# A change to a kernel

A Trainium2 kernel in Tile for eight cores. Each change is traced through the code before it is run; then its result is given, and at the end why.

## The inputs

From the reference program:

~~~python
kernel_name = 'mk_flamingo_gated_d1_seqx_r4_3b7e6b'
~~~

The reference program's inputs, by name, type and shape, before any split over the cores:

~~~text
x: bfloat16 [32, 112, 256]
ctx_1024: bfloat16 [32, 375, 256]
g_xattn: bfloat16 [1]
g_ffn: bfloat16 [1]
L0_xattn_Wq: bfloat16 [256, 256]
L0_xattn_bq: bfloat16 [256]
L0_xattn_Wk: bfloat16 [256, 256]
L0_xattn_bk: bfloat16 [256]
L0_xattn_Wv: bfloat16 [256, 256]
L0_xattn_bv: bfloat16 [256]
L0_xattn_Wo: bfloat16 [256, 256]
L0_xattn_bo: bfloat16 [256]
L0_ffn_w_router: bfloat16 [8, 256]
L0_ffn_w1: bfloat16 [8, 256, 352]
L0_ffn_w2: bfloat16 [8, 352, 256]
L0_ffn_w3: bfloat16 [8, 256, 352]
~~~

## The kernel

This version passes the check below.

~~~python
from concourse import bass, mybir
from concourse.kernels.custom_comms.operand import get_peer_info
from concourse.libnrt import PhysicalAddress, logical_to_physical_core_id
from concourse.bass_primitives import MemoryType
F32 = mybir.dt.float32
BF = mybir.dt.bfloat16
F16 = mybir.dt.float16
I32 = mybir.dt.int32
AF = mybir.ActivationFunctionType
OP = mybir.AluOpType
ET = mybir.EngineType
NB, T, D, KT, KP = 4, 112, 256, 3, 125
E, H = 8, 352
NC = E * H // 128
LAG = 3
def input_shard_spec():
    c = ("core_a", "core_b", "hbm")
    return {"x": (c, None, None), "ctx_1024": (c, None, None)}
def kernel(tc, ins, outs):
    nc = tc.nc
    x, ctx, out = ins["x"], ins["ctx_1024"], outs[0]
    p = "L0_xattn_"
    with (
        tc.sbuf_pool(name="const", bufs=1) as cst,
        tc.sbuf_pool(name="big", bufs=1) as big,
        tc.sbuf_pool(name="work", bufs=2) as wk,
        tc.sbuf_pool(name="small", bufs=4) as sw,
        tc.sbuf_pool(name="hidden", bufs=LAG + 2) as hp,
        tc.sbuf_pool(name="fallback", bufs=1) as fb,
        tc.tile_pool(name="dram", bufs=1, space=MemoryType.DRAM) as dr,
        tc.psum_pool(name="psS", bufs=2) as psS,
        tc.psum_pool(name="psO", bufs=1) as psO,
        tc.psum_pool(name="psM", bufs=3) as psM,
        tc.manual_schedule(engines={ET.PE, ET.Activation, ET.DVE, ET.Pool, ET.SP}),
    ):
        x_sb = big.tile([T, NB, D], BF, name="x_sb")
        ctx_sb = [big.tile([KP, KT, D], BF, name=f"ctx_sb{b}") for b in range(NB)]
        W = {n: cst.tile([128, 2, D], BF, name=n) for n in ("Wk", "Wq", "Wv", "Wo")}
        rows = cst.tile([1, 3, D], BF, name="rows")
        grow = cst.tile([1, 2], BF, name="grow")
        wr_sb = cst.tile([E, D], BF, name="wr_sb")
        w1 = cst.tile([128, 2, E * H], BF, name="w1")
        w3 = cst.tile([128, 2, E * H], BF, name="w3")
        w2 = cst.tile([128, NC, D], BF, name="w2")
        def load_w(q, n):
            q.dma_start(out=W[n][:], in_=ins[p + n].rearrange("(k p) c -> p k c", p=128))
        def load_ctx(q, b):
            q.dma_start(out=ctx_sb[b][:], in_=ctx[b].rearrange("(p k) d -> p k d", k=KT))
        def load_row(q, dst, n):
            q.dma_start(out=dst, in_=ins[n].rearrange("(o c) -> o c", o=1))
        load_ctx(nc.sync, 0)
        nc.scalar.dma_start(out=x_sb[:, 0], in_=x[0])
        load_w(nc.sync, "Wk")
        load_row(nc.scalar, rows[:, 0], p + "bq")
        load_w(nc.scalar, "Wq")
        load_w(nc.sync, "Wv")
        nc.sync.dma_start(out=x_sb[:, 1:], in_=x[1:].rearrange("b t d -> t b d"))
        load_ctx(nc.sync, 1)
        load_row(nc.sync, grow[:, 0:1], "g_xattn")
        load_row(nc.sync, grow[:, 1:2], "g_ffn")
        load_row(nc.sync, rows[:, 1], p + "bv")
        load_row(nc.sync, rows[:, 2], p + "bo")
        load_w(nc.sync, "Wo")
        nc.sync.dma_start(out=wr_sb[:], in_=ins["L0_ffn_w_router"][:, :])
        load_ctx(nc.sync, 2)
        load_ctx(nc.sync, 3)
        for e0 in range(0, E, 2):
            es = slice(e0, e0 + 2)
            for w, n in ((w1, "L0_ffn_w1"), (w3, "L0_ffn_w3")):
                for k in range(2):
                    nc.sync.dma_start(out=w[:, k, e0 * H:(e0 + 2) * H].rearrange("p (e h) -> p e h", e=2),
                                      in_=ins[n][es, k * 128:(k + 1) * 128].rearrange("e p h -> p e h"))
            if e0 % 4 == 0:
                c0 = e0 // 4 * (NC // 2)
                nc.sync.dma_start(out=w2[:, c0:c0 + NC // 2],
                                  in_=ins["L0_ffn_w2"][e0:e0 + 4].rearrange("e h d -> (e h) d").rearrange("(c p) d -> p c d", p=128))
        idb = cst.tile([128, 128], BF, name="idb")
        nc.gpsimd.memset(idb[:], 0.0)
        nc.gpsimd.affine_select(out=idb[:], in_=idb[:], compare_op=OP.not_equal, fill=1.0, base=0,
                                pattern=[[-1, 128]], channel_multiplier=1)
        pi = cst.tile([128, 1], I32, name="pi")
        nc.gpsimd.iota(pi[:], pattern=[[0, 1]], base=0, channel_multiplier=1)
        onesb = cst.tile([1, 128], BF, name="onesb")
        nc.vector.memset(onesb[:], 1.0)
        onesh = cst.tile([1, T], F16, name="onesh")
        nc.vector.memset(onesh[:], 1.0)
        mhalf = cst.tile([T, NB], F32, name="mhalf")
        nc.vector.memset(mhalf[:], -0.5)
        zb = cst.tile([128, 128], BF, name="zb")
        nc.vector.memset(zb[:], 0.0)
        ebase = cst.tile([T, E], F32, name="ebase")
        nc.vector.memset(ebase[:], 2.718281828459045)
        warm = cst.tile([T, 2], F32, name="warm")
        nc.scalar.activation(warm[:], mhalf[:, :2], AF.Exp)
        ctxT = big.tile([128, 2, NB, KT, 128], BF, name="ctxT")
        nc.vector.memset(ctxT[:, :, :, :, KP:], 0.0)
        idh = cst.tile([128, 128], F16, name="idh")
        nc.vector.tensor_copy(idh[:], idb[:])
        nc.vector.tensor_scalar(pi[:], pi[:], 4, 7, OP.arith_shift_right, OP.bitwise_and)
        msk = cst.tile([128, 8], F32, name="msk")
        for v in range(8):
            nc.vector.tensor_scalar(msk[:, v:v + 1], pi[:], float(v), 0.25, OP.is_equal, OP.mult)
        mk8 = cst.tile([128, 8, T], F16, name="mk8")
        nc.vector.tensor_copy(mk8[:], msk[:].unsqueeze(2).broadcast_to([128, 8, T]))
        kT = big.tile([128, 2, NB, KT, 128], BF, name="kT")
        V = big.tile([128, NB, KT, 16, 17], BF, name="V")
        qm = big.tile([128, NB, 2, 8, T], F16, name="qm")
        P = [[big.tile([128, 16 * T + 16], BF, name=f"P{i}{k}") for k in range(KT)] for i in range(2)]
        ssum = big.tile([T, NB, 16], F32, name="ssum")
        bad = cst.tile([1, 1], I32, name="bad")
        onesc = cst.tile([T, 128], BF, name="onesc")
        nc.gpsimd.memset(onesc[:], 1.0)
        xfb = big.tile([T, NB, D], F16, name="xfb")
        gT = big.tile([E, NB, T], BF, name="gT")
        GB = big.tile([128, NB, E, T], BF, name="GB")
        gD = [dr.tile([E, T], BF, name=f"gD{b}") for b in range(NB)]
        xb = big.tile([T, NB, D], F32, name="xb")
        x1 = big.tile([T, NB, D], F32, name="x1")
        xfT = big.tile([128, 2, NB, T], F16, name="xfT")
        wrT = cst.tile([128, 2, E], BF, name="wrT")
        mine = [big.tile([T, D], BF, name=f"mine{b}") for b in range(NB)]
        cols = cst.tile([128, 2], F32, name="cols")
        tg = cst.tile([128, 2], F32, name="tg")
        live = {}
        def ln_stats(src, tag):
            st = wk.tile([T, 6], F32, name="st" + tag)
            mv = wk.tile([T, 2], F32, name="mv" + tag)
            nc.vector.bn_stats(st[:], src)
            nc.vector.bn_aggr(mv[:], st[:])
            rs = wk.tile([T, 1], F32, name="rs" + tag)
            nc.gpsimd.tensor_scalar(rs[:], mv[:, 1:2], 1e-5, None, OP.add)
            nc.gpsimd.tensor_tensor(rs[:], rs[:], mhalf[:, :1], OP.pow)
            return mv, rs
        def ln_apply(eng, dst, src, mv, rs):
            eng.tensor_scalar(dst, src, mv[:, 0:1], rs[:, 0:1], OP.subtract, OP.mult)
        def q_ln(b):
            live["ln1", b] = ln_stats(x_sb[:, b], "a")
        def q_apply(b):
            mv, rs = live["ln1", b]
            xn = wk.tile([T, D], F16, name="xn")
            ln_apply(nc.vector, xn[:], x_sb[:, b], mv, rs)
            live["xn", b] = xn
        def q_tr(b):
            xp = psM.tile([128, 2, T], F16, name="m")
            for k in range(2):
                nc.tensor.transpose(xp[:, k], live["xn", b][:, k * 128:(k + 1) * 128], idh[:T, :T])
            xnT = wk.tile([128, 2, T], F16, name="xnT")
            nc.vector.tensor_copy(xnT[:], xp[:])
            live["xnT", b] = xnT
        def q_proj(b, gs, act=False):
            qp = psM.tile([128, 2, T], F32, name="m")
            q = wk.tile([128, 2, T], F16, name="q")
            for g in gs:
                for k in range(2):
                    nc.tensor.matmul(qp[:, g], lhsT=W["Wq"][:, k, g * 128:(g + 1) * 128], rhs=live["xnT", b][:, k],
                                     start=k == 0 and g == gs[0], stop=k == 1, skip_group_check=True)
            for g in gs:
                if act:
                    nc.scalar.activation(q[:, g], qp[:, g], AF.Identity, bias=cols[:, g:g + 1])
                else:
                    nc.vector.tensor_scalar(q[:, g], qp[:, g], cols[:, g:g + 1], None, OP.add)
            for g in gs:
                (nc.gpsimd if b and g else nc.vector).tensor_tensor(qm[:, b, g], q[:, g].unsqueeze(1).broadcast_to([128, 8, T]), mk8[:], OP.mult)
        def ctx_tr(b, k, act=False):
            cp = psM.tile([128, KT, 128], BF, name="m")
            for t in range(KT):
                nc.tensor.transpose(cp[:, t, :KP], ctx_sb[b][:, t, k * 128:(k + 1) * 128], idb[:KP, :KP])
            if act:
                nc.scalar.activation(ctxT[:, k, b, :, :KP], cp[:, :, :KP], AF.Copy)
            else:
                nc.vector.tensor_copy(ctxT[:, k, b, :, :KP], cp[:, :, :KP])
        def k_proj(b, g, act=False):
            kp = psM.tile([128, KT, 128], F32, name="m")
            for k in range(2):
                nc.tensor.matmul(kp[:], lhsT=W["Wk"][:, k, g * 128:(g + 1) * 128], rhs=ctxT[:, k, b], start=k == 0, stop=k == 1)
            if act:
                nc.scalar.activation(kT[:, g, b], kp[:], AF.Copy)
            else:
                nc.vector.tensor_copy(kT[:, g, b], kp[:])
        def v_proj(b, t):
            vp = psM.tile([128, 16, 16], F32, name="m")
            for k in range(2):
                nc.tensor.matmul(vp[:], lhsT=ctxT[:, k, b, t], rhs=W["Wv"][:, k], start=k == 0, stop=k == 1)
            nc.scalar.activation(V[:, b, t, :, :16], vp[:], AF.Copy)
        def scores(b, t, g):
            s = psS.tile([128, 2, 512], F32, name="s")
            for r in range(2):
                nc.tensor.matmul(s[:, r, :4 * T], lhsT=kT[:, g, b, t], rhs=qm[:, b, g, r * 4:r * 4 + 4], start=True, stop=True)
            nc.scalar.activation(
                P[b % 2][t][:, g * 8 * T:(g + 1) * 8 * T].rearrange("p (r c) -> p r c", r=2),
                s[:, :, :4 * T], AF.Exp)
        def av(b, t):
            if t == 0:
                live["o", b] = psO.tile([128, 16, 17], F32, name="o")
            o = live["o", b]
            for h in range(16):
                nc.tensor.matmul(o[:, h], lhsT=P[b % 2][t][:KP, h * T:h * T + 128], rhs=V[:KP, b, t, h],
                                 start=(t == 0 and h == 0), stop=t == KT - 1, skip_group_check=True)
            if t == KT - 1:
                rs = sw.tile([T, 16, 1], F32, name="rs")
                nc.vector.tensor_copy(ssum[:, b], o[:T, :, 16])
                nc.vector.reciprocal(rs[:], ssum[:, b].unsqueeze(2))
                on = wk.tile([T, 16, 16], F16, name="on")
                nc.vector.tensor_tensor(on[:], o[:T, :, :16], rs[:].broadcast_to([T, 16, 16]), OP.mult)
                live["on", b] = on
        def o_tr(b):
            onf = live["on", b][:].rearrange("p h d -> p (h d)")
            op = psM.tile([128, 2, T], F16, name="m")
            for k in range(2):
                nc.tensor.transpose(op[:, k], onf[:, k * 128:(k + 1) * 128], idh[:T, :T])
            oT = wk.tile([128, 2, T], F16, name="oT")
            if b == NB - 1:
                nc.scalar.activation(oT[:], op[:], AF.Copy)
            else:
                nc.vector.tensor_copy(oT[:], op[:])
            live["oT", b] = oT
        def o_proj(b):
            oT = live["oT", b]
            ap = psM.tile([T, D], F32, name="m")
            for k in range(2):
                nc.tensor.matmul(ap[:], lhsT=oT[:, k], rhs=W["Wo"][:, k], start=k == 0, stop=k == 1)
            nc.vector.scalar_tensor_tensor(x1[:, b], ap[:], tg[:T, 0:1], xb[:, b], OP.mult, OP.add)
            live["ln2", b] = ln_stats(x1[:, b], "b")
        def xf_apply(b):
            ln_apply(nc.vector, xfb[:, b], x1[:, b], *live["ln2", b])
        def xf_tr(b):
            fp = psM.tile([128, 2, T], F16, name="m")
            for k in range(2):
                nc.tensor.transpose(fp[:, k], xfb[:, b, k * 128:(k + 1) * 128], idh[:T, :T])
            if b > 1:
                nc.scalar.activation(xfT[:, :, b], fp[:], AF.Copy)
            else:
                nc.vector.tensor_copy(xfT[:, :, b], fp[:])
        def router(b):
            lp = psM.tile([T, E], F32, name="m")
            for k in range(2):
                nc.tensor.matmul(lp[:], lhsT=xfT[:, k, b], rhs=wrT[:, k], start=k == 0, stop=k == 1)
            l = sw.tile([T, E], F32, name="l")
            nc.vector.tensor_copy(l[:], lp[:])
            m8 = sw.tile([T, 8], F32, name="m8")
            nc.vector.max(m8[:], l[:])
            ex = sw.tile([T, E], F32, name="ex")
            nc.vector.tensor_scalar(ex[:], l[:], m8[:, 0:1], None, OP.subtract)
            sm = sw.tile([T, 1], F32, name="sm")
            live["r", b] = l, m8, ex, sm
        def soft(b):
            _, _, ex, sm = live["r", b]
            if b < 2:
                nc.scalar.activation(ex[:], ex[:], AF.Exp, accum_out=sm[:])
            else:
                nc.gpsimd.tensor_tensor(ex[:], ebase[:], ex[:], OP.pow)
        def gates(b):
            l, m8, ex, sm = live["r", b]
            if b > 1:
                nc.vector.reduce_sum(sm[:], ex[:], axis=mybir.AxisListType.X)
            nc.vector.reciprocal(sm[:], sm[:])
            nc.vector.scalar_tensor_tensor(ex[:], l[:], m8[:, 1:2], ex[:], OP.is_ge, OP.mult)
            g = sw.tile([T, E], BF, name="g")
            nc.vector.tensor_scalar(g[:], ex[:], sm[:], tg[:T, 1:2], OP.mult, OP.mult)
            live["g", b] = g
        def spread(b):
            gp = psM.tile([E, T], BF, name="m")
            nc.tensor.transpose(gp[:], live["g", b][:], idb[:T, :T])
            nc.vector.tensor_copy(gT[:, b], gp[:])
            nc.sync.dma_start(out=gD[b][:], in_=gT[:, b])
            nc.sync.dma_start(out=GB[:, b], in_=gD[b][:].unsqueeze(0).broadcast_to([128, E, T]))
        def check_sums(b0, b1):
            n = (b1 - b0) * 16
            src = ssum[:, b0:b1].rearrange("p b h -> p (b h)")
            cl = sw.tile([T, n], F32, name=f"cl{b0}")
            nc.vector.tensor_scalar(cl[:], src, 1e25, 1e-15, OP.min, OP.max)
            nc.vector.tensor_tensor(live["off"][:, b0 * 16:b1 * 16], cl[:], src, OP.not_equal)
        def check_count():
            cp = psM.tile([1, NB * 16], F32, name="m")
            nc.tensor.matmul(cp[:], lhsT=onesc[:, :1], rhs=live["off"][:], start=True, stop=True)
            nc.vector.reduce_max(bad[:], cp[:], axis=mybir.AxisListType.X)
        def check_load():
            live["bad"] = nc.values_load(bad[:], min_val=0, max_val=128)
        def exact_attention():
            on = live["on", NB - 1]
            onf = on[:].rearrange("p h d -> p (h d)")
            with tc.For_i(0, NB, 1) as b:
                with tc.For_i(0, 2, 1) as g:
                    kc = fb.tile([128, 1, 1, KT, KP], BF, name="kc")
                    nc.vector.tensor_copy(kc[:], kT[:, bass.ds(g, 1), bass.ds(b, 1), :, :KP])
                    with tc.For_i(0, 8, 1) as v:
                        qc = fb.tile([128, 1, 1, 1, T], F16, name="qc")
                        nc.vector.tensor_copy(qc[:], qm[:, bass.ds(b, 1), bass.ds(g, 1), bass.ds(v, 1)])
                        h = g * 8 + v
                        vh = fb.tile([KP, 1, KT, 1, 17], BF, name="vh")
                        nc.vector.tensor_copy(vh[:], V[:KP, bass.ds(b, 1), :, bass.ds(h, 1)])
                        sp = psM.tile([T, KT, KP], F32, name="m")
                        nc.tensor.matmul(sp[:], lhsT=qc[:, 0, 0, 0], rhs=kc[:, 0, 0], start=True, stop=True)
                        mx = fb.tile([T, 1], F32, name="mx")
                        nc.vector.reduce_max(mx[:], sp[:].rearrange("p k c -> p (k c)"), axis=mybir.AxisListType.X)
                        nc.vector.tensor_scalar(mx[:], mx[:], -1.0, None, OP.mult)
                        pe = fb.tile([T, KT, KP], BF, name="pe")
                        nc.scalar.activation(pe[:], sp[:], AF.Exp, bias=mx[:])
                        tp = psM.tile([KP, KT, 128], BF, name="m")
                        for t in range(KT):
                            nc.tensor.transpose(tp[:, t, :T], pe[:, t], idb[:T, :T])
                        pT = fb.tile([KP, KT, T], BF, name="pT")
                        nc.vector.tensor_copy(pT[:], tp[:, :, :T])
                        op = psM.tile([T, 17], F32, name="m")
                        for t in range(KT):
                            nc.tensor.matmul(op[:], lhsT=pT[:, t], rhs=vh[:, 0, t, 0], start=t == 0, stop=t == KT - 1)
                        rc = fb.tile([T, 1], F32, name="rc")
                        nc.vector.reciprocal(rc[:], op[:, 16:17])
                        nc.vector.tensor_scalar(on[:, bass.ds(h, 1)], op[:, :16].unsqueeze(1), rc[:], None, OP.mult)
                op = psM.tile([128, 2, T], F16, name="m")
                for k in range(2):
                    nc.tensor.transpose(op[:, k], onf[:, k * 128:(k + 1) * 128], idh[:T, :T])
                oT = fb.tile([128, 2, T], F16, name="oT")
                nc.vector.tensor_copy(oT[:], op[:])
                ap = psM.tile([T, D], F32, name="m")
                for k in range(2):
                    nc.tensor.matmul(ap[:], lhsT=oT[:, k], rhs=W["Wo"][:, k], start=k == 0, stop=k == 1)
                xr = fb.tile([T, 1, D], F32, name="xr")
                nc.vector.scalar_tensor_tensor(xr[:, 0], ap[:], tg[:T, 0:1], xb[:, bass.ds(b, 1)][:, 0], OP.mult, OP.add)
                nc.vector.tensor_copy(x1[:, bass.ds(b, 1)], xr[:])
                st = fb.tile([T, 6], F32, name="st")
                mv = fb.tile([T, 2], F32, name="mv")
                nc.vector.bn_stats(st[:], xr[:, 0])
                nc.vector.bn_aggr(mv[:], st[:])
                rs = fb.tile([T, 1], F32, name="rs")
                nc.gpsimd.tensor_scalar(rs[:], mv[:, 1:2], 1e-5, None, OP.add)
                nc.gpsimd.tensor_tensor(rs[:], rs[:], mhalf[:, :1], OP.pow)
                xf = fb.tile([T, 1, D], F16, name="xf")
                ln_apply(nc.vector, xf[:, 0], xr[:, 0], mv, rs)
                nc.vector.tensor_copy(xfb[:, bass.ds(b, 1)], xf[:])
                fp = psM.tile([128, 2, T], F16, name="m")
                for k in range(2):
                    nc.tensor.transpose(fp[:, k], xf[:, 0, k * 128:(k + 1) * 128], idh[:T, :T])
                fT = fb.tile([128, 2, 1, T], F16, name="fT")
                nc.vector.tensor_copy(fT[:, :, 0], fp[:])
                nc.vector.tensor_copy(xfT[:, :, bass.ds(b, 1)], fT[:])
                lp = psM.tile([T, E], F32, name="m")
                for k in range(2):
                    nc.tensor.matmul(lp[:], lhsT=fT[:, k, 0], rhs=wrT[:, k], start=k == 0, stop=k == 1)
                l = fb.tile([T, E], F32, name="l")
                nc.vector.tensor_copy(l[:], lp[:])
                m8 = fb.tile([T, 8], F32, name="m8")
                nc.vector.max(m8[:], l[:])
                ex = fb.tile([T, E], F32, name="ex")
                nc.vector.tensor_scalar(ex[:], l[:], m8[:, 0:1], None, OP.subtract)
                nc.gpsimd.tensor_tensor(ex[:], ebase[:], ex[:], OP.pow)
                sm = fb.tile([T, 1], F32, name="sm")
                nc.vector.reduce_sum(sm[:], ex[:], axis=mybir.AxisListType.X)
                nc.vector.reciprocal(sm[:], sm[:])
                nc.vector.scalar_tensor_tensor(ex[:], l[:], m8[:, 1:2], ex[:], OP.is_ge, OP.mult)
                ge = fb.tile([T, E], F32, name="ge")
                nc.vector.tensor_scalar(ge[:], ex[:], sm[:], tg[:T, 1:2], OP.mult, OP.mult)
                gd = fb.tile([T, E, T], BF, name="gd")
                nc.vector.tensor_tensor(gd[:], idb[:T, :T].unsqueeze(1).broadcast_to([T, E, T]),
                                        ge[:].unsqueeze(2).broadcast_to([T, E, T]), OP.mult)
                for i in range(2):
                    gp = psM.tile([128, 1, E // 2, T], F32, name="m")
                    nc.tensor.matmul(gp[:, 0], lhsT=onesc[:], rhs=gd[:, i * 4:i * 4 + 4], start=True, stop=True)
                    nc.vector.tensor_copy(GB[:, bass.ds(b, 1), i * 4:i * 4 + 4], gp[:])
        wp = psS.tile([128, 2, 512], F32, name="s")
        for i in range(24):
            nc.tensor.matmul(wp[:, 0, :128], lhsT=zb[:], rhs=zb[:], start=True, stop=True)
        q_ln(0)
        for i in range(2):
            for k in range(KT):
                nc.gpsimd.memset(P[i][k][:, 16 * T:], 0.0)
        nc.gpsimd.memset(V[:, :, :, :, 16:17], 1.0)
        ctx_tr(0, 0)
        ctx_tr(0, 1, act=True)
        q_apply(0)
        cp = psO.tile([128, 2], F32, name="o")
        for i in range(2):
            nc.tensor.matmul(cp[:, i:i + 1], lhsT=rows[:, 0, i * 128:(i + 1) * 128], rhs=onesb[:, :1],
                             start=i == 0, stop=True, skip_group_check=True)
        nc.vector.tensor_copy(cols[:], cp[:])
        q_tr(0)
        k_proj(0, 0, act=True)
        q_proj(0, (0,), act=True)
        k_proj(0, 1, act=True)
        q_proj(0, (1,), act=False)
        def once(i):
            if i == 4:
                gp = psM.tile([128, 2], F32, name="m")
                nc.tensor.matmul(gp[:], lhsT=onesb[:], rhs=grow[:], start=True, stop=True)
                nc.scalar.activation(tg[:], gp[:], AF.Tanh)
            elif i == 5:
                bvc = psM.tile([128, 2], F32, name="m")
                for k in range(2):
                    nc.tensor.matmul(bvc[:, k:k + 1], lhsT=rows[:, 1, k * 128:(k + 1) * 128], rhs=onesb[:, :1],
                                     start=k == 0, stop=True, skip_group_check=True)
                bvs = cst.tile([128, 2], BF, name="bvs")
                nc.vector.tensor_copy(bvs[:], bvc[:])
                live["bvs"] = bvs
            elif i == 6:
                bvs = live["bvs"]
                bp = psM.tile([1, D], F32, name="m")
                for k in range(2):
                    nc.tensor.matmul(bp[:], lhsT=bvs[:, k:k + 1], rhs=W["Wo"][:, k], start=k == 0, stop=k == 1)
                brow = cst.tile([1, D], F16, name="brow")
                nc.vector.tensor_tensor(brow[:], bp[:], rows[:, 2], OP.add)
                live["brow"] = brow
            elif i == 7:
                bb = psM.tile([T, D], F32, name="m")
                nc.tensor.matmul(bb[:], lhsT=onesh[:], rhs=live["brow"][:], start=True, stop=True)
                bbs = cst.tile([T, D], F32, name="bbs")
                nc.vector.tensor_scalar(bbs[:], bb[:], tg[:T, 0:1], None, OP.mult)
                live["bbs"] = bbs
            elif i == 8:
                wrp = psM.tile([128, 2, E], BF, name="m")
                for k in range(2):
                    nc.tensor.transpose(wrp[:, k], wr_sb[:, k * 128:(k + 1) * 128], idb[:E, :E])
                nc.vector.tensor_copy(wrT[:], wrp[:])
            if i in (8, 9, 14, 20):
                b = (8, 9, 14, 20).index(i)
                nc.gpsimd.tensor_tensor(xb[:, b], live["bbs"][:], x_sb[:, b], OP.add)
        def slot(b, j):
            nxt, prev, old = b + 1 < NB, b > 0, b > 1
            n, q, r = b + 1, b - 1, b - 2
            table = {
                0: [(nxt, lambda: q_ln(n)), (nxt, lambda: ctx_tr(n, 0))],
                1: [(nxt, lambda: q_apply(n)), (nxt, lambda: ctx_tr(n, 1)), (old, lambda: xf_tr(r))],
                2: [(nxt, lambda: q_tr(n)), (nxt, lambda: k_proj(n, 0)), (old, lambda: router(r)), (prev, lambda: o_tr(q))],
                3: [(nxt, lambda: q_proj(n, (0, 1))), (old, lambda: soft(r))],
                4: [(prev, lambda: o_proj(q)), (nxt, lambda: k_proj(n, 1)), (old, lambda: gates(r))],
                5: [(prev, lambda: xf_apply(q)), (old, lambda: spread(r))],
            }
            return [f for on, f in table[j] if on]
        for b in range(NB):
            for j in range(6):
                scores(b, j // 2, j % 2)
                if j < 3:
                    v_proj(b, j)
                if j in (1, 3, 5) and (b or j > 1):
                    av(*((b - 1, 2) if j == 1 else (b, j // 2 - 1)))
                for f in slot(b, j):
                    f()
                once(6 * b + j)
        def up(ps, w, c, rhs, start):
            for k in range(2):
                nc.tensor.matmul(ps, lhsT=w[:, k, c * 128:(c + 1) * 128], rhs=rhs[:, k], start=start and k == 0, stop=k == 1, skip_group_check=True)
        def pair_mm(c, bs, s):
            n = len(bs) * T
            rhs = xfT[:, :, bs[0]:bs[0] + len(bs)]
            for i, ps in enumerate(s):
                up(ps[:, :n], w1, c + i, rhs, True)
                up(ps[:, n:2 * n], w3, c + i, rhs, False)
        def banks():
            s = psS.tile([128, 2, 512], F32, name="s")
            return s, [s[:, 0], s[:, 1]]
        def pair_act(s):
            n = 2 * T
            sl = sw.tile([128, 2, n], BF, name="sla")
            h3 = sw.tile([128, 2, n], BF, name="h3")
            hs = hp.tile([128, 2, n], BF, name="hsa")
            nc.scalar.activation(sl[:], s[:, :, :n], AF.Silu)
            nc.scalar.activation(h3[:], s[:, :, n:2 * n], AF.Copy)
            nc.vector.tensor_tensor(hs[:], h3[:], sl[:], OP.mult)
            return hs
        def single(c, b):
            s = psS.tile([128, 2, 512], F32, name="s")
            for i, w in enumerate((w1, w3)):
                for m in range(3):
                    up(s[:, i, m * T:(m + 1) * T], w, c + m, xfT[:, :, b], m == 0)
            sl = sw.tile([128, 3 * T], BF, name="slb")
            h3 = sw.tile([128, 3 * T], BF, name="h3b")
            hs = hp.tile([128, 3, T], BF, name="hsb")
            nc.scalar.activation(sl[:], s[:, 0, :3 * T], AF.Silu)
            nc.scalar.activation(h3[:], s[:, 1, :3 * T], AF.Copy)
            nc.vector.tensor_tensor(hs[:].rearrange("p m t -> p (m t)"), h3[:], sl[:], OP.mult)
            return hs
        def owners(c):
            got = []
            for q in range(4):
                e = (c * 128 + q * 32) // H
                if got and got[-1][2] == e and got[-1][0] in (0, 64):
                    got[-1][1] = q * 32 + 32
                else:
                    got.append([q * 32, q * 32 + 32, e])
            return got
        def gating(job, hs):
            c, bs = job
            b0, nb = (bs, 1) if isinstance(bs, int) else (bs[0], len(bs))
            width = 3 if nb == 1 else 2
            todo = {}
            for i in range(width):
                for lo, hi, e in owners(c + i):
                    todo.setdefault((lo, hi), []).append((i, e))
            if width == 2 and len(todo) > 1:
                todo = {}
                cuts = sorted({v for i in range(2) for lo, hi, _ in owners(c + i) for v in (lo, hi)})
                for lo, hi in zip(cuts, cuts[1:]):
                    todo[lo, hi] = [(i, ((c + i) * 128 + lo) // H) for i in range(2)]
            for (lo, hi), parts in todo.items():
                while parts:
                    i, e = parts[0]
                    m = 1
                    while m < len(parts) and parts[m] == (i + m, e):
                        m += 1
                    pr = slice(lo, hi)
                    dst = hs[pr, i:i + m].rearrange("p m (b t) -> p m b t", b=nb)
                    g = GB[pr, b0:b0 + nb, e].unsqueeze(1).broadcast_to([hi - lo, m, nb, T])
                    nc.vector.tensor_tensor(dst, dst, g, OP.mult)
                    parts = parts[m:]
        def down(y, c, lhs, first, last):
            nc.tensor.matmul(y, lhsT=lhs, rhs=w2[:, c], start=first, stop=last, skip_group_check=True)
        jobs = [(c, [0, 1]) for c in range(0, NC, 2)] + [(c, [2, 3]) for c in range(0, NC - 6, 2)]
        jobs += [(c, b) for b in (2, 3) for c in (NC - 6, NC - 3)]
        done = []
        y = {}
        def flush(j):
            c, bs = jobs[j]
            hs = done[j]
            if j == 0:
                yy = psO.tile([T, 2, D], F32, name="o")
                y[0], y[1] = yy[:, 0], yy[:, 1]
            elif c == 0:
                y[2], y[3] = [psM.tile([T, D], F32, name="m")[:] for _ in range(2)]
            if isinstance(bs, int):
                for i in range(3):
                    down(y[bs], c + i, hs[:, i], False, c + i == NC - 1)
            else:
                for i in range(2):
                    for k, b in enumerate(bs):
                        down(y[b], c + i, hs[:, i, k * T:(k + 1) * T], c + i == 0 and b != 1, c + i == NC - 1)
            if c + (3 if isinstance(bs, int) else 2) == NC:
                for b in ([bs] if isinstance(bs, int) else bs):
                    nc.vector.tensor_tensor(mine[b][:], y[b], x1[:, b], OP.add)
        def pair_again(j):
            for i in range(2):
                s = psM.tile([128, 512], F32, name="m")
                pair_mm(jobs[j][0] + i, jobs[j][1], [s])
                sl = fb.tile([128, 2 * T], BF, name="sla")
                nc.scalar.activation(sl[:], s[:, :2 * T], AF.Silu)
                nc.vector.tensor_tensor(done[j][:, i], s[:, 2 * T:4 * T], sl[:], OP.mult)
        off = sw.tile([T, NB * 16], BF, name="off")
        live["off"] = off
        check_sums(0, 3)
        av(3, 2)
        check_sums(3, 4)
        tail = {0: [check_count], 1: [check_load], 3: [lambda: xf_tr(2), lambda: o_tr(3)],
                4: [lambda: router(2), lambda: soft(2), lambda: o_proj(3)], 5: [lambda: xf_apply(3)], 6: [lambda: gates(2), lambda: xf_tr(3)],
                7: [lambda: router(3), lambda: soft(3)], 8: [lambda: spread(2)], 9: [lambda: gates(3)], 10: [lambda: spread(3)]}
        for i, (a, bs) in enumerate(jobs):
            if isinstance(bs, int):
                gating(jobs[i - 2], done[i - 2])
                done.append(single(a, bs))
            else:
                s, halves = banks()
                pair_mm(a, bs, halves)
                if i == LAG:
                    with tc.If(live["bad"] != 0, preferred_fallthrough_block=False):
                        exact_attention()
                        for k in range(LAG):
                            pair_again(k)
                            if k < LAG - 2:
                                gating(jobs[k], done[k])
                        pair_mm(a, bs, halves)
                if i > 1:
                    gating(jobs[i - 2], done[i - 2])
                done.append(pair_act(s))
            for f in tail.get(i, ()):
                f()
            if i >= LAG:
                flush(i - LAG)
        n = len(jobs)
        gating(jobs[n - 2], done[n - 2])
        flush(n - 3)
        gating(jobs[n - 1], done[n - 1])
        flush(n - 2)
        flush(n - 1)
        every = [big.tile([T, 8, D], BF, name=f"every{b}") for b in range(NB)]
        o = out.rearrange("(r b) t d -> b t r d", r=8)
        with tc.collective(replica_groups=[list(range(8))], shared_outs=[t[:] for t in every], sems=NB) as cc:
            for arm in tc.SwitchCoreId([ET.Pool, ET.SP]):
                rank = arm.logical % 8
                base = arm.logical - rank
                def address(r):
                    return PhysicalAddress.from_phys(logical_to_physical_core_id(base + r, arm.node_id_4), arm.pa.node_id)
                if rank:
                    peer = get_peer_info(arm.pa, address(0))
                    for b in range(NB):
                        cc.remote_dma(every[b][:, rank], mine[b][:], remote_sem=cc.sems[b], pid=peer.peer_pid,
                                      routing_id=peer.peer_routing_id, dma_engine_mask=peer.peer_dma_mask)
                else:
                    cc.wait_entry_barrier(synchronizes=[t[:] for t in every])
                    total = sum(bin(get_peer_info(address(r), arm.pa).peer_dma_mask).count("1") for r in range(1, 8))
                    for b in range(NB):
                        cc.wait_inc(cc.sems[b], total, acquire=[every[b][:]])
                        nc.sync.dma_start(out=o[b, :, 0], in_=mine[b][:])
                        nc.sync.dma_start(out=o[b, :, 1:], in_=every[b][:, 1:])
~~~

## The check

Each version is built for the chip and then run in the instruction-level simulator with its race detector on. The run must end, and the outputs must be finite and agree with the reference within bounds. A version can fail by a data race, a semaphore race, a deadlock, NaN or inf, wrong values, a read of memory that it has not written, or a refusal by the build. The simulator fills memory that was never written with NaN and refuses most reads of bytes that still belong to an earlier tile. Tile gives a tile its slot at its first write; tiles of one tag take their slots in the order in which the code first writes them, while other ready work may be reordered; a deadlock over slots is found when the kernel is built.

## Change 1, to the kernel above

~~~diff
--- before.py
+++ after.py
@@ -13,6 +13,13 @@
 E, H = 8, 352
 NC = E * H // 128
 LAG = 3
+PLAN = """
+LN1 CT11* CT31* S000 CT10 V00* V01 LN3 S001 XN1 O5 S010 V02* QT1 LN2 KP10 S011 QP1 XN2 V11 QM10 QM11* S020 A00
+S021 O4 XN3 O6 KP11 S100 A01 O7 S101 CT21 V10* CT20 S110 QT2 A02 S111 ON0 QP2 QT3 S120 KP20 XB0 S121 A10 QM20
+QP3 A11 KP21 V12 QM21* XB1 QM31* OT0* QM30 S200 CT30 A12 ON1 S201 OP0 S210 OT1 KP31 S211 KP30 S220 V20* O8 XA0
+S221 OP1 V22* S300 V21* XA1 A20 XT0 S301 V31* S310 RO0 SO0 A21 A22 S311 ON2 XT1 V30* S320 RO1 SO1 V32* S321
+GA0 A30 A31 GA1 SP0 SP1 A32 ON3 CK1 CK0 J0 CC OT2 J1 XB2 XB3 J2 OP2 XA2
+"""
 def input_shard_spec():
     c = ("core_a", "core_b", "hbm")
     return {"x": (c, None, None), "ctx_1024": (c, None, None)}
@@ -23,7 +30,7 @@
     with (
         tc.sbuf_pool(name="const", bufs=1) as cst,
         tc.sbuf_pool(name="big", bufs=1) as big,
-        tc.sbuf_pool(name="work", bufs=2) as wk,
+        tc.sbuf_pool(name="work", bufs=NB) as wk,
         tc.sbuf_pool(name="small", bufs=4) as sw,
         tc.sbuf_pool(name="hidden", bufs=LAG + 2) as hp,
         tc.sbuf_pool(name="fallback", bufs=1) as fb,
@@ -140,16 +147,24 @@
             xn = wk.tile([T, D], F16, name="xn")
             ln_apply(nc.vector, xn[:], x_sb[:, b], mv, rs)
             live["xn", b] = xn
-        def q_tr(b):
+        def copy(dst, src, act):
+            if act:
+                nc.scalar.activation(dst, src, AF.Copy)
+            else:
+                nc.vector.tensor_copy(dst, src)
+        def q_tr(b, act=False):
             xp = psM.tile([128, 2, T], F16, name="m")
             for k in range(2):
                 nc.tensor.transpose(xp[:, k], live["xn", b][:, k * 128:(k + 1) * 128], idh[:T, :T])
             xnT = wk.tile([128, 2, T], F16, name="xnT")
-            nc.vector.tensor_copy(xnT[:], xp[:])
+            copy(xnT[:], xp[:], act)
             live["xnT", b] = xnT
+        def q_mask(b, g, eng):
+            eng.tensor_tensor(qm[:, b, g], live["q", b][:, g].unsqueeze(1).broadcast_to([128, 8, T]), mk8[:], OP.mult)
         def q_proj(b, gs, act=False):
             qp = psM.tile([128, 2, T], F32, name="m")
             q = wk.tile([128, 2, T], F16, name="q")
+            live["q", b] = q
             for g in gs:
                 for k in range(2):
                     nc.tensor.matmul(qp[:, g], lhsT=W["Wq"][:, k, g * 128:(g + 1) * 128], rhs=live["xnT", b][:, k],
@@ -159,29 +174,24 @@
                     nc.scalar.activation(q[:, g], qp[:, g], AF.Identity, bias=cols[:, g:g + 1])
                 else:
                     nc.vector.tensor_scalar(q[:, g], qp[:, g], cols[:, g:g + 1], None, OP.add)
-            for g in gs:
-                (nc.gpsimd if b and g else nc.vector).tensor_tensor(qm[:, b, g], q[:, g].unsqueeze(1).broadcast_to([128, 8, T]), mk8[:], OP.mult)
+            if b == 0:
+                for g in gs:
+                    q_mask(b, g, nc.vector)
         def ctx_tr(b, k, act=False):
             cp = psM.tile([128, KT, 128], BF, name="m")
             for t in range(KT):
                 nc.tensor.transpose(cp[:, t, :KP], ctx_sb[b][:, t, k * 128:(k + 1) * 128], idb[:KP, :KP])
-            if act:
-                nc.scalar.activation(ctxT[:, k, b, :, :KP], cp[:, :, :KP], AF.Copy)
-            else:
-                nc.vector.tensor_copy(ctxT[:, k, b, :, :KP], cp[:, :, :KP])
+            copy(ctxT[:, k, b, :, :KP], cp[:, :, :KP], act)
         def k_proj(b, g, act=False):
             kp = psM.tile([128, KT, 128], F32, name="m")
             for k in range(2):
                 nc.tensor.matmul(kp[:], lhsT=W["Wk"][:, k, g * 128:(g + 1) * 128], rhs=ctxT[:, k, b], start=k == 0, stop=k == 1)
-            if act:
-                nc.scalar.activation(kT[:, g, b], kp[:], AF.Copy)
-            else:
-                nc.vector.tensor_copy(kT[:, g, b], kp[:])
-        def v_proj(b, t):
+            copy(kT[:, g, b], kp[:], act)
+        def v_proj(b, t, act=True):
             vp = psM.tile([128, 16, 16], F32, name="m")
             for k in range(2):
                 nc.tensor.matmul(vp[:], lhsT=ctxT[:, k, b, t], rhs=W["Wv"][:, k], start=k == 0, stop=k == 1)
-            nc.scalar.activation(V[:, b, t, :, :16], vp[:], AF.Copy)
+            copy(V[:, b, t, :, :16], vp[:], act)
         def scores(b, t, g):
             s = psS.tile([128, 2, 512], F32, name="s")
             for r in range(2):
@@ -196,23 +206,21 @@
             for h in range(16):
                 nc.tensor.matmul(o[:, h], lhsT=P[b % 2][t][:KP, h * T:h * T + 128], rhs=V[:KP, b, t, h],
                                  start=(t == 0 and h == 0), stop=t == KT - 1, skip_group_check=True)
-            if t == KT - 1:
-                rs = sw.tile([T, 16, 1], F32, name="rs")
-                nc.vector.tensor_copy(ssum[:, b], o[:T, :, 16])
-                nc.vector.reciprocal(rs[:], ssum[:, b].unsqueeze(2))
-                on = wk.tile([T, 16, 16], F16, name="on")
-                nc.vector.tensor_tensor(on[:], o[:T, :, :16], rs[:].broadcast_to([T, 16, 16]), OP.mult)
-                live["on", b] = on
-        def o_tr(b):
+        def normalize(b):
+            o = live["o", b]
+            rs = sw.tile([T, 16, 1], F32, name="rs")
+            nc.vector.tensor_copy(ssum[:, b], o[:T, :, 16])
+            nc.vector.reciprocal(rs[:], ssum[:, b].unsqueeze(2))
+            on = wk.tile([T, 16, 16], F16, name="on")
+            nc.vector.tensor_tensor(on[:], o[:T, :, :16], rs[:].broadcast_to([T, 16, 16]), OP.mult)
+            live["on", b] = on
+        def o_tr(b, act=False):
             onf = live["on", b][:].rearrange("p h d -> p (h d)")
             op = psM.tile([128, 2, T], F16, name="m")
             for k in range(2):
                 nc.tensor.transpose(op[:, k], onf[:, k * 128:(k + 1) * 128], idh[:T, :T])
             oT = wk.tile([128, 2, T], F16, name="oT")
-            if b == NB - 1:
-                nc.scalar.activation(oT[:], op[:], AF.Copy)
-            else:
-                nc.vector.tensor_copy(oT[:], op[:])
+            copy(oT[:], op[:], act)
             live["oT", b] = oT
         def o_proj(b):
             oT = live["oT", b]
@@ -221,16 +229,13 @@
                 nc.tensor.matmul(ap[:], lhsT=oT[:, k], rhs=W["Wo"][:, k], start=k == 0, stop=k == 1)
             nc.vector.scalar_tensor_tensor(x1[:, b], ap[:], tg[:T, 0:1], xb[:, b], OP.mult, OP.add)
             live["ln2", b] = ln_stats(x1[:, b], "b")
-        def xf_apply(b):
-            ln_apply(nc.vector, xfb[:, b], x1[:, b], *live["ln2", b])
-        def xf_tr(b):
+        def xf_apply(b, eng):
+            ln_apply(eng, xfb[:, b], x1[:, b], *live["ln2", b])
+        def xf_tr(b, act=False):
             fp = psM.tile([128, 2, T], F16, name="m")
             for k in range(2):
                 nc.tensor.transpose(fp[:, k], xfb[:, b, k * 128:(k + 1) * 128], idh[:T, :T])
-            if b > 1:
-                nc.scalar.activation(xfT[:, :, b], fp[:], AF.Copy)
-            else:
-                nc.vector.tensor_copy(xfT[:, :, b], fp[:])
+            copy(xfT[:, :, b], fp[:], act)
         def router(b):
             lp = psM.tile([T, E], F32, name="m")
             for k in range(2):
@@ -410,31 +415,6 @@
                 for k in range(2):
                     nc.tensor.transpose(wrp[:, k], wr_sb[:, k * 128:(k + 1) * 128], idb[:E, :E])
                 nc.vector.tensor_copy(wrT[:], wrp[:])
-            if i in (8, 9, 14, 20):
-                b = (8, 9, 14, 20).index(i)
-                nc.gpsimd.tensor_tensor(xb[:, b], live["bbs"][:], x_sb[:, b], OP.add)
-        def slot(b, j):
-            nxt, prev, old = b + 1 < NB, b > 0, b > 1
-            n, q, r = b + 1, b - 1, b - 2
-            table = {
-                0: [(nxt, lambda: q_ln(n)), (nxt, lambda: ctx_tr(n, 0))],
-                1: [(nxt, lambda: q_apply(n)), (nxt, lambda: ctx_tr(n, 1)), (old, lambda: xf_tr(r))],
-                2: [(nxt, lambda: q_tr(n)), (nxt, lambda: k_proj(n, 0)), (old, lambda: router(r)), (prev, lambda: o_tr(q))],
-                3: [(nxt, lambda: q_proj(n, (0, 1))), (old, lambda: soft(r))],
-                4: [(prev, lambda: o_proj(q)), (nxt, lambda: k_proj(n, 1)), (old, lambda: gates(r))],
-                5: [(prev, lambda: xf_apply(q)), (old, lambda: spread(r))],
-            }
-            return [f for on, f in table[j] if on]
-        for b in range(NB):
-            for j in range(6):
-                scores(b, j // 2, j % 2)
-                if j < 3:
-                    v_proj(b, j)
-                if j in (1, 3, 5) and (b or j > 1):
-                    av(*((b - 1, 2) if j == 1 else (b, j // 2 - 1)))
-                for f in slot(b, j):
-                    f()
-                once(6 * b + j)
         def up(ps, w, c, rhs, start):
             for k in range(2):
                 nc.tensor.matmul(ps, lhsT=w[:, k, c * 128:(c + 1) * 128], rhs=rhs[:, k], start=start and k == 0, stop=k == 1, skip_group_check=True)
@@ -532,15 +512,11 @@
                 sl = fb.tile([128, 2 * T], BF, name="sla")
                 nc.scalar.activation(sl[:], s[:, :2 * T], AF.Silu)
                 nc.vector.tensor_tensor(done[j][:, i], s[:, 2 * T:4 * T], sl[:], OP.mult)
-        off = sw.tile([T, NB * 16], BF, name="off")
-        live["off"] = off
-        check_sums(0, 3)
-        av(3, 2)
-        check_sums(3, 4)
-        tail = {0: [check_count], 1: [check_load], 3: [lambda: xf_tr(2), lambda: o_tr(3)],
-                4: [lambda: router(2), lambda: soft(2), lambda: o_proj(3)], 5: [lambda: xf_apply(3)], 6: [lambda: gates(2), lambda: xf_tr(3)],
+        tail = {2: [check_load], 3: [lambda: xf_tr(2, True), lambda: o_tr(3, True)],
+                4: [lambda: router(2), lambda: soft(2), lambda: o_proj(3)], 5: [lambda: xf_apply(3, nc.vector)], 6: [lambda: gates(2), lambda: xf_tr(3, True)],
                 7: [lambda: router(3), lambda: soft(3)], 8: [lambda: spread(2)], 9: [lambda: gates(3)], 10: [lambda: spread(3)]}
-        for i, (a, bs) in enumerate(jobs):
+        def job(i):
+            a, bs = jobs[i]
             if isinstance(bs, int):
                 gating(jobs[i - 2], done[i - 2])
                 done.append(single(a, bs))
@@ -562,6 +538,39 @@
                 f()
             if i >= LAG:
                 flush(i - LAG)
+        live["off"] = sw.tile([T, NB * 16], BF, name="off")
+        pool, vec = nc.gpsimd, nc.vector
+        step = {
+            "S": lambda a, v: scores(*a),
+            "V": lambda a, v: v_proj(*a, act=not v),
+            "A": lambda a, v: av(*a),
+            "ON": lambda a, v: normalize(*a),
+            "CT": lambda a, v: ctx_tr(*a, act=v),
+            "LN": lambda a, v: q_ln(*a),
+            "XN": lambda a, v: q_apply(*a),
+            "QT": lambda a, v: q_tr(*a, act=v),
+            "QP": lambda a, v: q_proj(*a, (0, 1)),
+            "QM": lambda a, v: q_mask(*a, pool if v else vec),
+            "KP": lambda a, v: k_proj(*a, act=v),
+            "OT": lambda a, v: o_tr(*a, act=v),
+            "OP": lambda a, v: o_proj(*a),
+            "XB": lambda a, v: pool.tensor_tensor(xb[:, a[0]], live["bbs"][:], x_sb[:, a[0]], OP.add),
+            "XA": lambda a, v: xf_apply(*a, vec if v else pool),
+            "XT": lambda a, v: xf_tr(*a, act=v),
+            "RO": lambda a, v: router(*a),
+            "SO": lambda a, v: soft(*a),
+            "GA": lambda a, v: gates(*a),
+            "SP": lambda a, v: spread(*a),
+            "O": lambda a, v: once(*a),
+            "CK": lambda a, v: check_sums(*((0, 3) if a[0] == 0 else (3, 4))),
+            "CC": lambda a, v: check_count(),
+            "J": lambda a, v: job(*a),
+        }
+        for word in PLAN.split():
+            name = word.rstrip("*").rstrip("0123456789")
+            step[name]([int(d) for d in word[len(name):].rstrip("*")], word.endswith("*"))
+        for i in range(LAG, len(jobs)):
+            job(i)
         n = len(jobs)
         gating(jobs[n - 2], done[n - 2])
         flush(n - 3)
~~~

### Trace

1. The diff, in order.
 - `PLAN`: a string of step words.
 - `wk` goes from 2 to `NB`=4 buffers.
 - `copy` helper: ACT or DVE evacuation of psM tag "m".
 - `q_mask` split from `q_proj`: `qm[:, b, g]`, `live["q", b]`.
 - `ctx_tr`, `k_proj`, `v_proj`, `q_tr`, `o_tr`, `xf_tr` take `act`.
 - `normalize` split from `av`: psO tag "o", `ssum`, `on`.
 - `xf_apply` takes an engine.
 - The `xb` add leaves `once`; `slot` and its loop go.
 - `job(i)` wraps the job body; `tail` loses entry 0, and `check_load` moves to 2.
 - `live["off"]` is made before the plan; the `step` table runs the words, then jobs 3 onward.

2. Parsing. `word.rstrip("*").rstrip("0123456789")` on `V00*` gives "V", with digits [0, 0]; `S021` gives "S", [0, 2, 1]; `CC` gives "CC", []. Every name is in `step`, and digit counts fit the signatures: `scores` 3, `q_mask` 2 plus engine, `xf_apply` 1 plus engine, `once` 1. No call fails.

3. Completeness. S: 24 words, every b, t, g. V: 00 01 02, 11 10 12, 20 22 21, 31 30 32. A: 00 to 32, twelve. CT: 11 31 10 21 20 30; KP: 10 11 20 21 31 30; QM: 10 11 20 21 31 30. Batch 0 of CT, KP and QP is in the unchanged prologue, and `if b == 0` keeps its mask there. LN, XN, QT, QP have 1 to 3; ON 0 to 3; XB 0 to 3; OT, OP, XA 0 to 2, with batch 3 in `tail`. O4 to O8 each appear once. Nothing is lost.

4. Is any operand read before its write in program order? Batch 1: `LN1`, `XN1`, `QT1`, `QP1`, `QM10 QM11*`, then `S100`; CT11 and CT10 precede `KP10`, and `KP11` precedes `S100`. Batch 2: LN2, XN2, QT2, QP2, QM20, QM21 before `S200`; CT21, CT20, KP20, KP21 too. Batch 3: LN3, XN3, QT3, QP3, QM31, QM30 before S200; CT31, CT30 before KP31, KP30, all before `S300`. V waits for both ctxT halves: V11 and V10 follow CT10; V20 follows CT20; V31 follows CT30. Closed.

5. Is P overwritten or read early? `P[b % 2][t]` is shared by b and b+2. A00, A01, A02 all stand before `S111`, hence before `S200`. A10, A11 stand before S200 and A12 before S201, all ahead of `S300`. The other way: A00 follows S001; A02 follows S021; A12 follows S121; A22 (fourth line) follows S221; A32 follows S321. V also precedes: V12 before A12, V21 and V22 before A21 A22, V32 before S321. The last head's slice is 15*112=1680 to 1808, and columns from 1792 come from the prologue memset. Closed.

6. psO, one buffer. The prologue `cp` ends with `cols`. o0 is first written at A00 and last read at ON0; A10 comes after ON0. ON1 precedes A20, ON2 precedes A30, ON3 precedes J0. Flush 0's `yy` is taken in job 3. Each next first write thus follows the previous tile's last read, so no slot cycle. The split of `normalize` moves the release later, but every pair stays ordered. Each o is 16*17*4=1088 bytes, one bank, with one `start` at t=0, h=0; t runs 0, 1, 2 in order for each b, so the bank's bits are cleared only once.

7. psM, three buffers; psS, two. Every planned step evacuates its own "m" tile before returning; `router` copies lp to l, `check_count` reduces at once, `spread` copies gp. scores and `pair_act` consume their "s" tile in the step. No tile is carried past another's first write. Jobs keep their code: y[2], y[3] take two of three "m" slots from flush of job 11, after the last tail entry at 10. Closed against deadlock.

8. `CT31*` early: PE and ACT wait for ctx_sb[3] before S000. Does its DMA wait on compute? `load_ctx(nc.sync, 3)` sits among loads which have no compute producer. It costs time only.

9. wk rotation. "q" gets two tiles from batch 0 and one each from 1, 2, 3: five for four slots. The fifth, at QP3, reuses the first, whose readers, the `b == 0` mask, came in the prologue. live["q", 1] to live["q", 3] hold distinct slots until their QM words. xn, xnT, on, oT, and both ln sets number at most four each. `on` of batch 3 therefore survives for `exact_attention` and `o_tr(3)`.

10. SBUF growth: one wk set is xn 512, xnT 448, q 448, on 512, oT 448, and six small tags of 32 each, 2560; two more sets are 5120 bytes. Totals: const 45120, big 101824, wk 10240, small about 15000, hidden 7840, fallback about 7600, near 187600. The Trainium skill gives about 208 KiB usable per partition. It fits with more than 20 KiB spare.

11. Engines. `XA0`, `XA1`, `XA2` run `tensor_scalar` on Pool: x1 and xfb in SBUF, scalars mv and rs F32 in SBUF. The Trainium skill bars GpSimd from PSUM; no operand is there. `QM*` and XB on Pool read q, mk8, bbs, x_sb, all SBUF. Vector evacuation `V00*` reads PSUM and writes bf16 to SBUF, and ACT Copy of F16 or BF PSUM tiles is a read; narrow reads of PSUM are allowed. Two PSUM inputs to one DVE instruction occur nowhere new.

12. Cross-engine order. Pool now writes xfb, and `xf_tr` reads it on PE; ACT and DVE write disjoint V slices. All pass through tiles, so Tile places the waits. Pool cores not being a barrier matters for Pool-to-Pool reads of other partitions; `rs` and XA stay in the same partitions, and Tile waits anyway.

13. Constants. O5 makes bvs, O6 brow, O4 tg, O7 bbs from tg and brow: line order is O5, O4, O6, O7. XB0 follows O7; O8 precedes RO0. XB0, OT0 precede OP0; XB1, OT1 precede OP1; XB2 and OT2 precede OP2; XB3 precedes `o_proj(3)` at tail 4. XA0 then XT0, RO0, SO0, GA0, SP0; batch 1 likewise, before J0 reads `xfT[:, :, 0:2]`.

14. Checks and fallback. CK1 follows ON3; CK0 needs ON0 to ON2. Together they fill off columns 48:64 and 0:48 before CC. bad is written by CC and loaded by `check_load` in J2's tail, before `tc.If(live["bad"] != 0` in job 3. XA2 ends the plan, so xf_tr(2) at tail 3 reads a written xfb; the exact path rewrites the same bytes earlier in order. Gating in J2 reads GB of batches 0 and 1, after SP0 SP1. `done` is appended 0, 1, 2, then 3 on.

15. Forecast: no fault found. The riskiest new access is `scores` on `P[b % 2][t]` two batches later; the plan places A02 before S200 and A12 before S300. Psum "o" is the next, closed by ON0 before A10. What remains is builder behaviour around Pool `tensor_scalar` with pointer scalars. The version should pass.

Verdict before the run: it passes the check (chance of passing: 89 in 100).

### Result

The version passed the check.

## Why change 1 passed

A near version read memory that it had not written, or went out of bounds:

~~~text
concourse.bass_interp.WorkerFailure: Worker process crashed during simulation: 1 (exit code 1), 2 (exit code 1), 3 (exit code 1), 4 (exit code 1), 5 (exit code 1), 6 (exit code 1), 7 (exit code 1), 8 (exit code 1)
Worker 1 raised RuntimeError: Attempt to read data for sbuf tensor bad_219 (id: 43) accessed memory that's uninitialized
(The other workers' errors are in this exception's `raised`, and on stderr.)
~~~

From that version to this one:

~~~diff
--- before.py
+++ after.py
@@ -15,9 +15,9 @@
 LAG = 3
 PLAN = """
-O4 LN1 CT11* S000 O5 LN2 V00 S001 CT10 XN1 V01* S010 V02* LN3 KP10* S011 XN2 QT1 KP11 S020 QP1 CT31 A00 S021
-QM10 O6 QM11* A01 QT2 S100 CT20 QP2 A02 CT21 S101 V12* V11 ON0 S110 KP21 QM21* QM20* O7 CT30 S111 KP20 S120
-XB0 V10* XB1 XB2 OT0 S121 XN3 O8 A10 V31* QT3 OP0 S200 A11 S201 QP3 A12 V20 S210 ON1 KP30 XA0* QM30* S211
-QM31* OT1 KP31 S220 XT0 OP1 S221 V22* V21* S300 RO0 A20 SO0 S301 XA1* A21 GA0 V30* S310 XT1 A22 ON2 XB3 S311
-RO1 SO1 V32* S320 A30 GA1 S321 SP0 A31 SP1 OT2* CK0 J0 A32 ON3 J1 CK1 J2 CC OP2 XA2
+LN1 CT11* CT31* S000 CT10 V00* V01 LN3 S001 XN1 O5 S010 V02* QT1 LN2 KP10 S011 QP1 XN2 V11 QM10 QM11* S020 A00
+S021 O4 XN3 O6 KP11 S100 A01 O7 S101 CT21 V10* CT20 S110 QT2 A02 S111 ON0 QP2 QT3 S120 KP20 XB0 S121 A10 QM20
+QP3 A11 KP21 V12 QM21* XB1 QM31* OT0* QM30 S200 CT30 A12 ON1 S201 OP0 S210 OT1 KP31 S211 KP30 S220 V20* O8 XA0
+S221 OP1 V22* S300 V21* XA1 A20 XT0 S301 V31* S310 RO0 SO0 A21 A22 S311 ON2 XT1 V30* S320 RO1 SO1 V32* S321
+GA0 A30 A31 GA1 SP0 SP1 A32 ON3 CK1 CK0 J0 CC OT2 J1 XB2 XB3 J2 OP2 XA2
 """
 def input_shard_spec():
@@ -513,5 +513,5 @@
                 nc.scalar.activation(sl[:], s[:, :2 * T], AF.Silu)
                 nc.vector.tensor_tensor(done[j][:, i], s[:, 2 * T:4 * T], sl[:], OP.mult)
-        tail = {1: [check_load], 3: [lambda: xf_tr(2, True), lambda: o_tr(3, True)],
+        tail = {2: [check_load], 3: [lambda: xf_tr(2, True), lambda: o_tr(3, True)],
                 4: [lambda: router(2), lambda: soft(2), lambda: o_proj(3)], 5: [lambda: xf_apply(3, nc.vector)], 6: [lambda: gates(2), lambda: xf_tr(3, True)],
                 7: [lambda: router(3), lambda: soft(3)], 8: [lambda: spread(2)], 9: [lambda: gates(3)], 10: [lambda: spread(3)]}
~~~

The easiest place to break is the load of `bad`, because the plan string now places the check words freely among the jobs. `values_load(bad[:]` runs in `check_load`, and only `check_count` writes the tile, through `nc.vector.reduce_max(bad[:], cp[:]`. In this version `PLAN` ends `CK1 CK0 J0 CC OT2 J1 XB2 XB3 J2 OP2 XA2`. CC therefore writes `bad` before J1, and `tail = {2: [check_load]` loads it in J2, ahead of `tc.If(live["bad"] != 0` in job 3. Both CK words precede CC, so `off` is full when counted.

The near version ended `J1 CK1 J2 CC OP2 XA2` and loaded in `tail = {1: [check_load]`. The load came in J1, before the word that writes `bad`. Its message names that tile: `sbuf tensor bad_219` "accessed memory that's uninitialized". A load cannot wait for a write that comes later in the code, so ordering by dependencies does not help.

Moving the load to key 2 alone would still precede CC in the old plan (not run); the new place of CC is what decides. The deciding rule, a write before the first read, comes from the code's order and the message.

The `P[b % 2][t]` reuse holds as well: A02 precedes S200 and A12 precedes S300.

On a chip. No chip run of this version is shown, and a pass in the simulator leaves that open.

The trace in hindsight. Step 14 decided it: it follows `bad` from CC to J2's tail and on to job 3, the order the near version lacked. Step 15 ranks the P reuse as riskiest; that risk is also closed, by step 5. The recount agrees: five "q" tiles for four slots, 10240 bytes for the work pool, about 187600 bytes in all. The pass settles the open doubt of step 15 about `tensor_scalar` on Pool with pointer scalars, for the build and the simulator only.

To carry over. When a plan string reorders steps that share a tile with a separately keyed table, place the writing word and the loading entry on one timeline, and check that the write comes before the first load.
